# A change to a kernel

A Trainium2 kernel in raw Bass. Each change is traced through the code before it is run; then its result is given, and at the end why.

## The inputs

From the reference program:

~~~python
kernel_name = 'mk_gps_d1_gnn_r8_7c1fde'
~~~

The reference program's inputs, by name, type and shape:

~~~text
x: float32 [2500, 512]
src: int32 [40000]
dst: int32 [40000]
edge_type_10: int32 [40000]
edge_weight: float32 [40000]
L0_gnn_Wq: float32 [2, 512, 512]
L0_gnn_bq: float32 [2, 512]
L0_gnn_Wk: float32 [2, 512, 512]
L0_gnn_bk: float32 [2, 512]
L0_gnn_Wv: float32 [2, 512, 512]
L0_gnn_bv: float32 [2, 512]
L0_gnn_Ws: float32 [2, 512, 512]
L0_gnn_bs: float32 [2, 512]
L0_gnn_W1: float32 [512, 1024]
L0_gnn_b1: float32 [1024]
L0_gnn_W2: float32 [1024, 512]
L0_gnn_b2: float32 [512]
L0_gnn_ln_g: float32 [512]
L0_gnn_ln_b: float32 [512]
L0_mix_W_in: float32 [512, 512]
L0_mix_b_in: float32 [512]
L0_mix_Wq: float32 [64, 32]
L0_mix_Wk: float32 [64, 32]
L0_mix_Wv: float32 [64, 64]
L0_mix_W_out: float32 [512, 512]
L0_mix_b_out: float32 [512]
L0_ffn_w_gate: float32 [1408, 512]
L0_ffn_w_up: float32 [1408, 512]
L0_ffn_w_down: float32 [512, 1408]
~~~

## The kernel

This version passes the check below. Parts that the changes do not touch are left out, as marked.

~~~python
from contextlib import ExitStack
import concourse.bass as bass
from concourse import mybir
P = 128
N = 2500
C = 512
KC = C // P
H = 8
D = C // H
E = 40000
LAYERS = 2
NT = -(-N // P)
NP = NT * P
LAST = N - (NT - 1) * P
ET = -(-E // P)
EK = -(-ET // P)
CH = 16
G = -(-(ET + NT - 1) // CH)
SLOTS = CH * G
RUN = G * P
U = 16
TURNS = SLOTS // U
# ... lines 23 to 39 left out
class Memory:
# ... lines 41 to 47 left out
    def sb(self, name, shape, dt=F32):
        return self.stack.enter_context(self.nc.sbuf_tensor(f"{self.prefix}_{name}", shape, dt))
    def ps(self, name, shape, dt=F32):
        return self.stack.enter_context(self.nc.psum_tensor(f"{self.prefix}_{name}", shape, dt))
    def sem(self, name):
        self.sems.append(self.nc.alloc_semaphore(f"{self.prefix}_{name}"))
        return self.sems[-1]
class Chain:
    def __init__(self, engine, sem, base=0):
        self.engine, self.sem, self.base, self.n = engine, sem, base, 0
    def then(self, ins):
        ins.then_inc(self.sem, 1)
        self.n += 1
    def wait(self):
        self.engine.wait_ge(self.sem, self.base + self.n)
# ... lines 63 to 66 left out
        last = pe.matmul(out, left[i], right[j], start=start and n == 0, stop=stop and n == 2)
    return last
def turns(engine, n, body):
    body(0)
    with engine.Fori(1, n) as t:
        body(t)
def turns_ahead(engine, n, body):
    body(0, False)
    with engine.Fori(1, n - 1) as t:
        body(t, False)
    body(n - 1, True)
def later(t):
    return not isinstance(t, int) or t > 0
def make_constants(nc, mem, T):
    T["ident"] = mem.sb("ident", [P, P])
    T["identb"] = mem.sb("identb", [P, P], BF16)
    T["lane"] = mem.sb("lane", [P, P])
    T["laneb"] = mem.sb("laneb", [P, P], BF16)
# ... lines 85 to 90 stand in the diff
        flip = m.ps("flip", [H, P])
        zeroed, built, masks, flipped, done = (m.sem(x) for x in ("zeroed", "built", "masks", "flipped", "done"))
        with nc.Block() as block:
            @block.gpsimd
            def _(pool):
# ... lines 96 to 101 stand in the diff
            @block.vector
            def _(vec):
                vec.wait_ge(built, 2)
                vec.tensor_copy(identb[:], ident[:]).then_inc(done, 1)
                vec.tensor_copy(laneb[:], lane[:]).then_inc(done, 1)
                vec.tensor_reduce(T["head_of"][:], ident[:].rearrange("p (c h) -> p h c", h=H), AX.X,
                                  ALU.add).then_inc(masks, 1)
                vec.tensor_reduce(T["chunk_of"][:], ident[:].rearrange("p (c h) -> p c h", h=H), AX.X,
                                  ALU.add).then_inc(masks, 1)
                vec.wait_ge(flipped, 1)
                vec.tensor_copy(T["of_head"][:], flip[:]).then_inc(done, 1)
            @block.tensor
            def _(pe):
                pe.wait_ge(masks, 2)
                pe.transpose(flip[:], T["head_of"][:], ident[:]).then_inc(flipped, 1)
def share_edges(nc, mem, T):
    T["full_at"] = mem.sb("full_at", [P, NT], I32)
# ... lines 119 to 124 stand in the diff
    T["last"] = mem.sb("last", [P, RUN], BF16)
    T["linked"] = mem.sb("linked", [H, 2 * CH, 2 * CH])
def order_edges(nc, a, T, ordered):
    with ExitStack() as stack:
        m = Memory(nc, stack, "disorder")
        R, W = 125, E // 125
        here = m.sb("here", [R, W], I32)
        after = m.sb("after", [R, W], I32)
# ... lines 133 to 135 left out
        total = m.ps("total", [P, 1])
        landed, filled, steps, counted, summed = (m.sem(s) for s in ("landed", "filled", "steps", "counted", "summed"))
        with nc.Block() as block:
            @block.gpsimd
            def _(pool):
                pool.memset(ones[:], 1.0).then_inc(filled, 1)
                pool.memset(count[:], 0.0).then_inc(filled, 1)
            @block.sync
            def _(sp):
                sp.dma_start(here[:], a["dst"].rearrange("(r w) -> r w", w=W)).then_inc(landed, 16)
                sp.dma_start(after[0:R - 1, :], a["dst"][1:E - W + 1].rearrange("(r w) -> r w", w=W)
                             ).then_inc(landed, 16)
                sp.dma_start(after[R - 1:R, 0:W - 1], a["dst"][E - W + 1:E].rearrange("(r w) -> r w", r=1)
                             ).then_inc(landed, 16)
                sp.dma_start(after[R - 1:R, W - 1:W], a["dst"][E - 1:E].rearrange("(r w) -> r w", r=1)
                             ).then_inc(landed, 16)
            @block.vector
            def _(vec):
                vec.wait_ge(landed, 64)
                vec.tensor_tensor(down[:], here[:], after[:], ALU.is_gt).then_inc(steps, 1)
                vec.wait_ge(filled, 2)
                vec.wait_ge(steps, 1)
                vec.tensor_reduce(count[0:R, :], down[:], AX.X, ALU.add).then_inc(counted, 1)
                vec.wait_ge(summed, 1)
                vec.tensor_copy(T["disorder"][:], total[:]).then_inc(steps, 1)
            @block.tensor
            def _(pe):
                pe.wait_ge(filled, 2)
                pe.wait_ge(counted, 1)
                pe.matmul(total[:], ones[:], count[:], start=True, stop=True).then_inc(summed, 1)
    with ExitStack() as stack:
# ... lines 167 to 174 left out
        before = m.sb("before", [P, P])
# ... lines 176 to 180 left out
        filled, chunk_in, tiles_in, widened, steps, placed, loads, going, sent, keyed, lower = (
            m.sem(s) for s in ("filled", "chunk_in", "tiles_in", "widened", "steps", "placed", "loads", "going",
# ... lines 183 to 185 left out
        with nc.Block() as block:
            @block.gpsimd
            def _(pool):
                with pool.If(disordered(pool)):
                    pool.memset(before[:], 1.0).then_inc(lower, 1)
# ... lines 191 to 193 left out
                    pool.affine_select(out=before[:], in_=before[:], compare_op=ALU.is_gt, fill=0.0, base=0,
                                       pattern=[[-1, P]], channel_multiplier=1).then_inc(filled, 1)
                    def turn(t):
                        pool.wait_ge(placed, t + 1)
                        pool.sem_inc(going, 1)
                        for k in range(2):
                            pool.indirect_dma_start(ordered[k], bass.IndirectOffsetOnAxis(ap=index[:, 0:1], axis=0),
                                                    load[:, k:k + 1], None).then_inc(sent, 16)
# ... lines 202 to 204 left out
            def _(sp):
                with sp.If(disordered(sp)):
                    sp.wait_ge(filled, 3)
                    for k, name in enumerate(("dst", "src")):
                        sp.dma_start(tiles[:, k, 0:ET - 1], a[name][0:(ET - 1) * P].rearrange("(t p) -> p t", p=P),
                                     allow_slow_non_contiguous=True).then_inc(tiles_in, 16)
                        sp.dma_start(tiles[0:E % P, k, ET - 1:ET],
                                     a[name][(ET - 1) * P:E].rearrange("(p o) -> p o", o=1)).then_inc(tiles_in, 16)
                    for n in range(E // CHUNK):
                        if n:
                            sp.wait_ge(widened, n)
                        sp.dma_start(wide[:], a["dst"][n * CHUNK:(n + 1) * CHUNK].partition_broadcast(P)
                                     ).then_inc(chunk_in, 16)
            @block.vector
            def _(vec):
                with vec.If(disordered(vec)):
# ... lines 221 to 230 left out
                    def turn(t):
# ... lines 232 to 251 left out
def index_edges(nc, a, T, ordered, xn_dram):
    with ExitStack() as stack:
        m = Memory(nc, stack, "index")
        raw = m.sb("raw", [P, 2, EK, P], I32)
        rows = m.sb("rows", [P, 2, EK, P])
# ... lines 257 to 269 left out
        slot = m.sb("slot", [P, SLOTS])
        part = m.sb("part", [P, 1])
        tile_of = m.sb("tile_of", [P, SLOTS])
        etile = m.sb("etile", [P, SLOTS])
        diag = m.sb("diag", [NT, 2, NT])
        begins = m.sb("begins", [NT, 2])
        begun = m.sb("begun", [NT, SLOTS])
        step_up = m.sb("step_up", [NT, P])
        step = m.sb("step", [P, SLOTS])
        pick = m.sb("pick", [P, EK, SLOTS])
        dst = m.sb("dst", [P, SLOTS])
        okl = m.sb("okl", [P, SLOTS])
        okh = m.sb("okh", [P, SLOTS])
        spread = m.sb("spread", [P, RUN])
        seg = m.sb("seg", [P, RUN])
        diff = m.sb("diff", [P, RUN])
        ends = m.sb("ends", [P, 2, CH])
        endv = m.sb("endv", [H, 2 * CH])
        neq = m.sb("neq", [H, 2 * CH, 2 * CH])
        psb = m.ps("psb", [P, NT])
        psd = m.ps("psd", [P, SLOTS])
# ... lines 291 to 296 stand in the diff
        copied, begun_done, stepped = m.sem("copied"), m.sem("begun"), m.sem("stepped")
        full = E // P - (EK - 1) * P
        rest = E % P
        flip_groups = [(g, min(4, G - g)) for g in range(0, G, 4)]
        x = m.sb("x", [P, NT, C])
        ln = LayerNorm(nc, m, GN)
        x_in = [m.sem(f"x_in{g}") for g in range(GROUPS)]
        padded, normed, stored = (m.sem(n) for n in ("padded", "normed", "stored"))
        with nc.Block() as block:
            @block.gpsimd
            def _(pool):
                ln.set_eps(pool)
                pool.memset(x[:, NT - 1, :], 0.0).then_inc(padded, 1)
                pool.memset(raw[:, 0, :, :], -1).then_inc(filled, 1)
                pool.memset(raw[:, 1, :, :], 0).then_inc(filled, 1)
                pool.memset(ones[:], 1.0).then_inc(built, 1)
                pool.iota(slot[:], [[1, SLOTS]], base=0, channel_multiplier=0,
                          allow_small_or_imprecise_dtypes=True).then_inc(built, 1)
                pool.iota(part[:], [[0, 1]], base=0, channel_multiplier=1,
                          allow_small_or_imprecise_dtypes=True).then_inc(built, 1)
            @block.sync
            def _(sp):
# ... lines 319 to 332 left out
                    for k, name in enumerate(("dst", "src")):
                        load(k, a[name])
                def rows_of(dram, g, n):
                    return dram[g * NODES:g * NODES + n * P, :].rearrange("(t p) c -> p t c", p=P)
                for g in range(GROUPS):
                    n = GN if g < GROUPS - 1 else GN - 1
# ... lines 339 to 344 stand in the diff
                sp.wait_ge(stored, 16 * GROUPS)
            @block.scalar
            def _(act):
                for g in range(GROUPS):
                    ln.root(act, g)
            @block.vector
            def _(vec):
                c = Chain(vec, step_done)
                def normalise(g):
# ... lines 354 to 356 left out
                    for n in range(GN):
                        at = x[:, g * GN + n, :]
                        ln.apply(vec, n, at, at).then_inc(normed, 1)
                vec.wait_ge(landed, 96)
                c.then(vec.tensor_scalar(rows[:, 0], raw[:, 0], 1.0, None, ALU.add))
                c.then(vec.tensor_copy(rows[:, 1], raw[:, 1]))
                c.wait()
                for d in range(NT):
                    c.then(vec.tensor_scalar(junk[:], rows[:, 0].rearrange("p k e -> p (k e)"),
# ... lines 366 to 368 left out
                vec.nop().then_inc(counted, 1)
# ... lines 370 to 396 left out
                ident = T["ident"][0:NT, 0:NT]
                c.then(vec.tensor_tensor(diag[:, 0, :], cum[0:NT, 0:NT], ident, ALU.mult))
                c.then(vec.tensor_tensor(diag[:, 1, :], dshift[0:NT, :], ident, ALU.mult))
# ... lines 400 to 402 left out
                c.then(vec.tensor_scalar(begun[:], slot[0:NT, :], begins[:, 0:1], None, ALU.is_ge))
                c.then(vec.tensor_scalar(step_up[:], ones[0:NT, :], begins[:, 1:2], None, ALU.mult))
                c.wait()
                vec.nop().then_inc(begun_done, 1)
                vec.wait_ge(stepped, 2)
                c.then(vec.tensor_scalar(tile_of[:], psd[:], -1.0, None, ALU.add))
                c.then(vec.tensor_tensor(etile[:], slot[:], pss[:], ALU.add))
# ... lines 410 to 414 left out
                for k in range(EK):
                    c.then(vec.tensor_scalar(pick[:, k, :], etile[:], -float(P * k), part[:, 0:1], ALU.add,
                                             ALU.is_equal))
                c.wait()
                vec.nop().then_inc(picked, 1)
                normalise(1)
                normalise(2)
                vec.wait_ge(placed, 2)
                c.then(vec.memset(T["local"][:, SLOTS:], -1.0))
                c.then(vec.tensor_copy(T["src"][:], pss[:]))
                c.then(vec.tensor_scalar(dst[:], psd[:], -1.0, None, ALU.add))
                c.then(vec.tensor_scalar(step[:], tile_of[:], -float(P), None, ALU.mult))
# ... lines 427 to 432 stand in the diff
                c.wait()
                c.then(vec.tensor_tensor(okl[:], okl[:], okh[:], ALU.mult))
                c.wait()
                c.then(vec.tensor_tensor(dst[:], dst[:], okl[:], ALU.mult))
                c.wait()
                for cc in range(CH):
                    c.then(vec.tensor_copy(
                        spread[:].rearrange("p (g c h) -> p g c h", c=CH, h=H)[:, :, cc, :],
# ... lines 441 to 446 stand in the diff
                    vec.tensor_copy(seg[:, g * P:(g + k) * P], pst[n % 2][:, 0:k * P]).then_inc(copied, 1)
                vec.wait_ge(copied, len(flip_groups))
                same, first, last = T["same"], T["first"], T["last"]
                c.then(vec.memset(same[:, 0:1], NEG))
                c.then(vec.memset(same[:, RUN:RUN + 1], NEG))
                c.then(vec.tensor_tensor(diff[:, 1:RUN], seg[:, 1:RUN], seg[:, 0:RUN - 1], ALU.not_equal))
                c.then(vec.tensor_scalar(first[:], seg[:], seg[:, 0:1], NEG, ALU.not_equal, ALU.mult))
# ... lines 454 to 457 left out
                vec.nop().then_inc(ends_done, 1)
# ... lines 459 to 469 left out
            def _(pe):
# ... lines 471 to 473 left out
                pe.wait_ge(begun_done, 1)
                pe.matmul(psd[:], ones[0:NT, :], begun[:], start=True, stop=True).then_inc(stepped, 1)
                pe.matmul(pss[:], step_up[:], begun[:], start=True, stop=True).then_inc(stepped, 1)
                pe.wait_ge(picked, 1)
                for k, out in ((0, psd), (1, pss)):
# ... lines 479 to 484 stand in the diff
                        pe.wait_ge(copied, n - 1)
                    for j in range(k):
                        last = pe.transpose(pst[n % 2][:, j * P:(j + 1) * P], spread[:, (g + j) * P:(g + j + 1) * P],
                                            T["ident"][:])
                    last.then_inc(turned, 1)
# ... lines 490 to 492 left out
def project_nodes(nc, a, T, layer, x_dram, enc_dram, k_dram, v_dram, base_dram):
    with ExitStack() as stack:
# ... lines 495 to 505 left out
        psT = [m.ps(f"psT{i}", [P, KC * P]) for i in range(2)]
        psP = [m.ps(f"psP{i}", [P, C]) for i in range(4)]
        w_in = [m.sem(f"w_in{i}") for i in range(RAW)]
        bias_in = m.sem("bias_in")
        w_highs, w_lows, xT_high = (m.sem(s) for s in ("w_highs", "w_lows", "xT_high"))
        x_in = [m.sem(f"x_in{b}") for b in range(2)]
        enc_in = [m.sem(f"enc_in{b}") for b in range(2)]
        kv_out = [m.sem(f"kv_out{b}") for b in range(2)]
        base_out = [m.sem(f"base_out{b}") for b in range(2)]
        turned, xT_ready, projected, ready, split, biased = (
            m.sem(s) for s in ("turned", "xT_ready", "projected", "ready", "split", "biased"))
        qp = T["q_parts"]
        T2 = NT // 2
        with nc.Block() as block:
            @block.sync
            def _(sp):
                for b in range(2):
                    sp.dma_start(x[:, b, :], x_dram[b * P:(b + 1) * P, :]).then_inc(x_in[b], 16)
                for j, n in enumerate(names):
# ... lines 525 to 530 left out
                    sp.dma_start(bias[:, j], a[f"L0_gnn_b{n}"][layer, :].partition_broadcast(P)).then_inc(bias_in, 16)
                def pair(t, end):
                    for b in range(2):
                        if not end:
                            sp.wait_ge(turned, t * 2 + b + 1)
                            sp.dma_start(x[:, b, :], x_dram[bass.ds((t * 2 + 2 + b) * P, P), :]).then_inc(x_in[b], 16)
                    for b in range(2):
                        if later(t):
                            sp.wait_ge(base_out[b], t * 16)
                        sp.dma_start(enc[:, b, :], enc_dram[bass.ds((t * 2 + b) * P, P), :]).then_inc(enc_in[b], 16)
                    for b in range(2):
                        sp.wait_ge(ready, t * 8 + b * 4 + S_ + 1)
                        sp.dma_start(base_dram[bass.ds((t * 2 + b) * P, P), :], enc[:, b, :]).then_inc(base_out[b], 16)
# ... lines 544 to 547 left out
            def _(pe):
                def flip(t, b):
                    pe.wait_ge(x_in[b], t * 16 + 16)
                    for k in range(KC):
                        last = pe.transpose(psT[b][:, k * P:(k + 1) * P], x[:, b, k * P:(k + 1) * P], T["ident"][:])
                    last.then_inc(turned, 1)
# ... lines 554 to 571 left out
            def _(act):
                def high(t, b):
                    act.wait_ge(turned, t * 2 + b + 1)
                    act.copy(xT[:, b, 0].rearrange("p k n -> p (k n)"), psT[b][:]).then_inc(xT_high, 1)
                for i in range(4 * KC):
                    act.wait_ge(w_in[i % RAW], i // RAW * 16 + 16)
                    act.copy(w[:, 0, i, :], raw[:, i % RAW, :]).then_inc(w_highs, 1)
                    if i == KC - 1:
                        high(0, 0)
                def pair(t, end):
                    for b in range(2):
                        if not (end and b):
                            high(t + b, 1 - b)
                        for j, dram in ((K_, k_dram), (V_, v_dram)):
                            act.wait_ge(ready, t * 8 + b * 4 + j + 1)
                            act.dma_start(dram[bass.ds((t * 2 + b) * P, P), :], out[:, b, j - 1, :]).then_inc(kv_out[b], 16)
# ... lines 588 to 591 left out
            def _(vec):
# ... lines 593 to 604 left out
                def pair(t, end):
                    for b in range(2):
# ... lines 607 to 620 left out
                        part = [one(qp[:, k, bass.ds(i, 1), :]) for k in range(3)]
                        vec.wait_ge(ready, t * 8 + b * 4 + Q_ + 1)
                        for k in range(2):
                            c.then(vec.tensor_scalar(part[k], q, 1.0, None, ALU.mult))
                            c.wait()
                            c.then(vec.tensor_tensor(q, q, part[k], ALU.subtract))
                            c.wait()
                        c.then(vec.tensor_scalar(part[2], q, 1.0, None, ALU.mult))
                turns_ahead(vec, T2, pair)
            @block.gpsimd
            def _(pool):
                pool.wait_ge(bias_in, 16 * 4)
                def pair(t):
                    for b in range(2):
                        pool.wait_ge(enc_in[b], t * 16 + 16)
                        pool.tensor_tensor(enc[:, b, :], enc[:, b, :], bias[:, S_, :], ALU.add).then_inc(biased, 1)
                turns(pool, T2, pair)
def gather(pool, T, t, half, bufs, index, table, landed, copied, started, freed, later_):
    h = U // 2
    if later_:
        pool.wait_ge(freed, (t - 1) * U + half * h + h)
    pool.tensor_copy(index[:, half, :], T["src"][:, bass.ds(t * U + half * h, h)]).then_inc(copied, 1)
    pool.wait_ge(copied, t * 2 + half + 1)
    pool.sem_inc(started, 1)
    for u in range(half * h, half * h + h):
        pool.indirect_dma_start(bufs[:, u, :], None, table,
                                bass.IndirectOffsetOnAxis(ap=index[:, half, u - half * h:u - half * h + 1], axis=0)
                                ).then_inc(landed[u], 16)
def node_tiles(nc, engine, T, slot, n):
    return nc.values_load_multi_w_load_instructions(T["tile_of"][0:1, bass.ds(slot, n)], engines=[engine.engine],
                                                    min_val=0, max_val=NT - 1)[1]
def score_edges(nc, a, T, layer, k_dram, scores):
    with ExitStack() as stack:
        m = Memory(nc, stack, f"score{layer}")
        h, B = U // 2, 4
# ... lines 656 to 678 stand in the diff
                    for half in range(2):
                        gather(pool, T, t, half, kbuf, index, k_dram, landed, copied, started, multiplied, later(t))
# ... lines 681 to 699 stand in the diff
                        for i in range(B):
                            u = j * B + i
                            vec.wait_ge(landed[u], t * 16 + 16)
                            vec.wait_ge(queried, t * U + u + 1)
                            vec.tensor_tensor(prod[:, j, i, :], psQ[i][:], kbuf[:, u, :],
                                              ALU.mult).then_inc(multiplied, 1)
                        vec.wait_ge(multiplied, t * U + j * B + V)
                        if later(t) and j == 0:
                            vec.wait_ge(kept, t)
                        vec.tensor_reduce(found[:, j], prod[:, j, 0:V].rearrange("p i (h d) -> p i h d", h=H), AX.X,
                                          ALU.add).then_inc(reduced, 1)
# ... lines 711 to 729 stand in the diff
                            u = j * B + i
                            d = tiles[i]
                            if later(t) or j:
                                pe.wait_ge(multiplied, t * U + u - B + 1)
                            for k in range(3):
                                last = pe.matmul(psQ[i][:], hotT[:, j % 2, i, :], one(qp[:, k, bass.ds(d, 1), :]),
                                                 start=(k == 0), stop=(k == 2))
                            last.then_inc(queried, 1)
                turns(pe, TURNS, turn)
            @block.scalar
            def _(act):
                def keep(t):
                    act.wait_ge(reduced_act, t * ACT_SUMS + ACT_SUMS)
                    act.sem_inc(looked_act, 1)
                    act.copy(of_turn(t)[:, :, V * H:B * H], found_act[:].rearrange("p j i h -> p j (i h)")
                             ).then_inc(kept_act, 1)
                def add_up(t, j):
                    if later(t) and j == 0:
                        act.wait_ge(kept_act, t)
                    for i in range(V, B):
                        act.wait_ge(multiplied, t * U + j * B + i + 1)
                        for head in range(H):
                            at = prod[:, j, i, head * D:(head + 1) * D]
                            act.activation(at, at, ACT.Copy, accum_out=found_act[:, j, i - V, head:head + 1]
# ... lines 754 to 765 stand in the diff
                            add_up(t - 1, U // B - 2 + j)
                            if j == 1:
                                keep(t - 1)
                turns(act, TURNS, turn)
                for j in range(U // B - 2, U // B):
                    add_up(TURNS - 1, j)
                keep(TURNS - 1)
def soften(nc, T, layer, scores, weights):
    with ExitStack() as stack:
        m = Memory(nc, stack, f"soft{layer}")
        near = m.sb("near", [P, G, P])
        rows = m.sb("rows", [P, RUN])
# ... lines 778 to 784 left out
        pst = [m.ps(f"pst{i}", [P, 4, P]) for i in range(2)]
        psw = [m.ps(f"psw{i}", [P, 4, P]) for i in range(2)]
        pse = m.ps("pse", [H, 2 * CH])
        psb = m.ps("psb", [P, 2 * CH])
        nearby = m.sem("nearby")
        turned, in_rows, steps, ends_done, ends_in, best_done, best_out, ready, exped, returned, stored = (
            m.sem(x) for x in ("turned", "in_rows", "steps", "ends_done", "ends_in", "best_done", "best_out", "ready",
# ... lines 792 to 795 left out
        with nc.Block() as block:
            @block.tensor
            def _(pe):
                for n, (g, k) in enumerate(parts):
# ... lines 800 to 804 left out
                    last.then_inc(turned, 1)
# ... lines 806 to 818 left out
            def _(act):
                for n, (g, k) in enumerate(parts):
                    act.copy(near[:, g:g + k, :].rearrange("p k (c h) -> p k c h", c=CH), by_g[:, g:g + k]
                             ).then_inc(nearby, 1)
                for n, (g, k) in enumerate(parts):
                    act.wait_ge(ready, n + 1)
                    act.activation(rows[:, g * P:(g + k) * P], rows[:, g * P:(g + k) * P], ACT.Exp,
                                   scale=float(D) ** -0.5).then_inc(exped, 1)
            @block.vector
            def _(vec):
                c = Chain(vec, steps)
                same, first, last = T["same"], T["first"], T["last"]
                for n, (g, k) in enumerate(parts):
                    vec.wait_ge(turned, n + 1)
# ... lines 833 to 843 left out
                vec.nop().then_inc(ends_done, 1)
# ... lines 845 to 861 left out
                for n, (g, k) in enumerate(parts):
                    s = slice(g * P, (g + k) * P)
                    vec.tensor_tensor(rows[:, s], rows[:, s], top[:, s], ALU.subtract).then_inc(ready, 1)
# ... lines 865 to 868 left out
def aggregate(nc, a, T, layer, v_dram, weights, agg, base_dram, x):
    with ExitStack() as stack:
        m = Memory(nc, stack, f"agg{layer}")
        h, B, R = U // 2, 4, 8
        vbuf = m.sb("vbuf", [P, U, C])
        index = m.sb("index", [P, 2, h], I32)
        hot = m.sb("hot", [P, U, P])
# ... lines 876 to 879 left out
        landed = [m.sem(f"landed{u}") for u in range(U)]
        copied, hots, staged, beside, weighted, summed, blank, evicted, kept, started = (
            m.sem(x) for x in ("copied", "hots", "staged", "beside", "weighted", "summed", "blank", "evicted",
                               "kept", "started"))
        base_in = m.sem("base_in")
        local = T["local"]
        parts = ((0, C // 2), (C // 2, AW))
        with nc.Block() as block:
            @block.sync
            def _(sp):
                def tile(t):
                    if later(t):
                        sp.wait_ge(weighted, t * U)
                    sp.dma_start(one(x[:, bass.ds(t, 1), :]), base_dram[bass.ds(t * P, P), :]).then_inc(base_in, 16)
                turns(sp, NT, tile)
                sp.wait_ge(base_in, 16 * NT)
            @block.gpsimd
            def _(pool):
                def turn(t):
                    for half in range(2):
                        gather(pool, T, t, half, vbuf, index, v_dram, landed, copied, started, weighted, later(t))
                turns(pool, TURNS, turn)
            @block.vector
            def _(vec):
                vec.memset(zeros[:], 0.0).then_inc(blank, 1)
                def stage(t, half):
                    if later(t):
                        vec.wait_ge(weighted, (t - 1) * U + half * h + h)
                        vec.wait_ge(beside, (t - 1) * (U // B) + (half * h + h) // B)
# ... lines 909 to 911 left out
                    vec.wait_ge(staged, t * 2 + half + 1)
                def turn(t):
                    for u in range(U):
# ... lines 915 to 918 left out
                        vec.tensor_scalar(hot[:, u, :], T["lane"][:], local[:, bass.ds(t * U + u, 1)], None,
                                          ALU.is_equal).then_inc(hots, 1)
# ... lines 921 to 932 left out
            def _(act):
                act.wait_ge(blank, 1)
                act.sem_inc(evicted, 2)
                for d in range(NT):
                    full = act.value_load(T["full_at"][0:1, d:d + 1], min_val=1, max_val=SLOTS + 1)
                    act.wait_ge(summed, full if d < NT - 1 else SLOTS + 1)
                    for e, (lo, hi) in enumerate(parts):
                        act.copy(agg[:, d, lo:hi], psA[:, d % 2, e, 0:hi - lo]).then_inc(kept, 1)
                    act.wait_ge(kept, 2 * d + 2)
                    act.copy(psA[:, d % 2, :, 0:C // 2 + H], zeros[:]).then_inc(evicted, 1)
            @block.tensor
            def _(pe):
# ... lines 945 to 950 left out
                def turn(t):
                    for u in range(U):
# ... lines 953 to 955 left out
                        pe.wait_ge(hots, t * U + u + 1)
# ... lines 957 to 965 left out
def combine(nc, a, T, layer, agg, x, out_dram):
    final = layer == LAYERS - 1
    with ExitStack() as stack:
# ... lines 969 to 973 left out
        scaled_vec, done_vec = m.sem("scaled_vec"), m.sem("done_vec")
        gb_in, steps, summed, shifted, normed, scaled, done, stored = (
            m.sem(s) for s in ("gb_in", "steps", "summed", "shifted", "normed", "scaled", "done", "stored"))
# ... lines 977 to 981 left out
        with nc.Block() as block:
            @block.sync
            def _(sp):
                if final:
                    sp.dma_start(gb[:, 0], a["L0_gnn_ln_g"].partition_broadcast(P)).then_inc(gb_in, 16)
                    sp.dma_start(gb[:, 1], a["L0_gnn_ln_b"].partition_broadcast(P)).then_inc(gb_in, 16)
                for g in range(GROUPS):
                    if not final:
                        sp.wait_ge(summed, (g + 1) * GN)
                    elif (g + 1) * GN <= ON_POOL:
                        sp.wait_ge(done, (g + 1) * GN)
                    else:
                        sp.wait_ge(done_vec, (g + 1) * GN - ON_POOL)
                    sp.dma_start(rows_of(out_dram, g), x[:, g * GN:(g + 1) * GN, :]).then_inc(stored, 16)
                sp.wait_ge(stored, 16 * GROUPS)
            @block.vector
            def _(vec):
# ... lines 999 to 1003 left out
                def add(g):
                    for t in tiles(g):
                        at = agg[:, t, 0:C].rearrange("p (h d) -> p h d", h=H)
# ... lines 1007 to 1031 left out
            def _(act):
                for g in range(GROUPS):
                    if final:
                        ln.root(act, g)
                        act.wait_ge(shifted, g + 1)
                        for n, t in enumerate(tiles(g)):
                            act.activation(x[:, t, :], x[:, t, :], ACT.Identity, bias=shift[:, g, n:n + 1],
                                           scale=ln.rstd[:, n:n + 1]).then_inc(normed, 1)
            @block.gpsimd
            def _(pool):
                if final:
                    ln.set_eps(pool)
                    pool.wait_ge(gb_in, 32)
                    for t in range(ON_POOL):
                        pool.wait_ge(normed, t + 1)
                        pool.tensor_tensor(x[:, t, :], x[:, t, :], gb[:, 0], ALU.mult).then_inc(scaled, 1)
                        pool.wait_ge(scaled, t + 1)
                        pool.tensor_tensor(x[:, t, :], x[:, t, :], gb[:, 1], ALU.add).then_inc(done, 1)
class LayerNorm:
    def __init__(self, nc, m, n, prefix="ln"):
# ... lines 1052 to 1057 left out
        self.all_st = m.sem(f"{prefix}_all_st")
        self.have_eps, self.have_st, self.have_mv, self.have_std, self.have_rstd = (
            m.sem(x) for x in (f"{prefix}_have_eps", f"{prefix}_have_st", f"{prefix}_have_mv", f"{prefix}_have_std", f"{prefix}_have_rstd"))
    def set_eps(self, engine):
        engine.memset(self.eps[:], EPS).then_inc(self.have_eps, 1)
    def stats(self, vec, row, turn=0):
        for t in range(self.n):
            vec.bn_stats(self.st[:, t, :], row(t)).then_inc(self.have_st, 1)
        vec.wait_ge(self.have_st, (turn + 1) * self.n)
# ... lines 1067 to 1069 left out
    def root(self, act, turn=0):
        if isinstance(turn, int) and turn == 0:
            act.wait_ge(self.have_eps, 1)
        act.wait_ge(self.have_mv, (turn + 1) * self.n)
        act.activation(self.std[:], self.mv[:, :, 1], ACT.Sqrt, bias=self.eps[:, 0:1]).then_inc(self.have_std, 1)
    def scale(self, vec, turn=0):
        vec.wait_ge(self.have_std, turn + 1)
        vec.reciprocal(self.rstd[:], self.std[:]).then_inc(self.have_rstd, 1)
        vec.wait_ge(self.have_rstd, turn + 1)
        vec.wait_ge(self.have_mv, (turn + 1) * self.n)
    def apply(self, vec, t, out, in_):
        return vec.tensor_scalar(out, in_, self.mv[:, t, 0:1], self.rstd[:, t:t + 1], ALU.subtract, ALU.mult)
def turn_group(pe, T, tile, psT, turned, free, wait_free):
    for n in range(GN):
        if wait_free(n) is not None:
            pe.wait_ge(free, wait_free(n))
        for k in range(KC):
            last = pe.transpose(psT[n % 2][:, k, :], tile[:, n, k * P:(k + 1) * P], T["ident"][:])
        last.then_inc(turned, 1)
def node_mlp(nc, a, T, y_dram, enc_dram, qT, folded, x3_dram, y3_dram):
    with ExitStack() as stack:
# ... lines 1091 to 1107 left out
        psT = [m.ps(f"psT{i}", [P, KC, P]) for i in range(2)]
# ... lines 1109 to 1111 left out
        w_in = [m.sem(f"w_in{i}") for i in range(RAW)]
        b_in, w_highs, w_lows, x_in, x_biased, mixed, enc_mixed, x3_out, y3_out, enc_used = (
            m.sem(s) for s in ("b_in", "w_highs", "w_lows", "x_in", "x_biased", "mixed", "enc_mixed", "x3_out", "y3_out",
                               "enc_used"))
        q_in, q_free, b1_in, b_sum, yres_biased = (m.sem(s) for s in ("q_in", "q_free", "b1_in", "b_sum", "yres_biased"))
# ... lines 1117 to 1130 left out
        with nc.Block() as block:
# ... lines 1132 to 1177 left out
            def _(pe):
                def flip(g, n):
                    if n == 0:
                        pe.wait_ge(y_in, g * 16 + 16)
                    if later(g) or n >= 2:
                        pe.wait_ge(yT_in, g * GN + n - 1)
                    for k in range(KC):
                        last = pe.transpose(psT[n % 2][:, k, :], y[:, n, k * P:(k + 1) * P], T["ident"][:])
                    last.then_inc(turned, 1)
# ... lines 1187 to 1338 left out
def project_slices(nc, a, T, xn_dram, qT, folded):
    with ExitStack() as stack:
# ... lines 1341 to 1362 left out
        psT = [m.ps(f"psT{i}", [P, KC, P]) for i in range(2)]
# ... lines 1364 to 1371 left out
        with nc.Block() as block:
            @block.gpsimd
            def _(pool):
                pool.memset(wqkv[:], 0.0).then_inc(s["zeroed"], 1)
                pool.memset(ones[:], 1.0).then_inc(s["ones_in"], 1)
                pool.memset(vall[:, :, :, 4 * D:VW], 1.0).then_inc(s["ones_in"], 1)
                pool.memset(kmax[:], -3e38).then_inc(s["ones_in"], 1)
                pool.memset(kv[:], 0.0).then_inc(s["ones_in"], 1)
# ... lines 1380 to 1401 left out
            def _(pe):
                def flip(g):
                    pe.wait_ge(s["x_in"], g * 16 + 16)
                    turn_group(pe, T, x, psT, s["turned"], s["xT_in"], lambda n: g * GN + n - 1 if n >= 2 else None)
# ... lines 1406 to 1475 left out
            def _(act):
# ... lines 1477 to 1485 left out
                def group(g, end):
# ... lines 1487 to 1492 left out
                    for n in range(GN):
                        act.wait_ge(s["projected"], g * GN + n + 1)
                        ps = psQ[n % 2]
# ... lines 1496 to 1565 left out
                    vec.tensor_scalar(kdiag[:, e, :], T["ident"][:], ktop[:, e:e + 1], None, ALU.mult
                                      ).then_inc(s["ktopped"], 1)
# ... lines 1568 to 1588 left out
def quantise_weights(nc, a, T, W):
    with ExitStack() as stack:
# ... lines 1591 to 1597 left out
        half = m.sb("half", [P, 3, n_groups])
        psT = [m.ps(f"psT{i}", [P, 4, P]) for i in range(4)]
        landed = [[m.sem(f"landed{i}_{q}") for q in range(pieces)] for i in range(3)]
        steps, sized, signed, chosen, ready, turned, taken, lows = (
# ... lines 1602 to 1607 left out
        with nc.Block() as block:
            @block.sync
            def _(sp):
                for i, (src, ro, co, _t) in enumerate(sources):
                    if i >= 2:
                        sp.wait_ge(turned, (i - 1) * batches)
                    for q in range(pieces):
                        sp.dma_start(w[:, i % 2].rearrange("p (r c) e -> p r c e", r=ro)[:, cuts[i][q]:cuts[i][q + 1]],
                                     src[:, cuts[i][q]:cuts[i][q + 1]]).then_inc(landed[i][q], 16)
            @block.scalar
            def _(act):
# ... lines 1619 to 1626 left out
                def take(i):
                    flat = sources[i][3][:].rearrange("p c r -> p (c r)")
# ... lines 1629 to 1640 left out
            def _(vec):
# ... lines 1642 to 1662 left out
                flat = [W["downT"][:, part].rearrange("p c r -> p (c r)") for part in range(2)]
                for b in range(batches):
                    n = 2 * batches + b
                    at = slice(b * 4 * P, (b + 1) * 4 * P)
# ... lines 1667 to 1670 left out
            def _(pool):
                for i in range(3):
                    for q, at in enumerate(piece[i]):
                        pool.wait_ge(signed, i * pieces + q + 1)
                        pool.wait_ge(chosen, i * pieces + q + 1)
                        pool.tensor_tensor(w[:, i % 2, at], w[:, i % 2, at], mag[:, i % 2, at],
                                           ALU.mult).then_inc(ready, 1)
            @block.tensor
            def _(pe):
                for i, (_s, ro, co, _t) in enumerate(sources):
                    pe.wait_ge(ready, (i + 1) * pieces)
                    wv = w[:, i % 2].rearrange("p (r c) e -> p r c e", r=ro)
                    for b in range(batches):
                        n = i * batches + b
                        if n >= 4:
                            pe.wait_ge(taken, n - 3)
                        if n >= 2 * batches + 4:
                            pe.wait_ge(lows, n - 2 * batches - 3)
                        for j in range(4):
                            cc, rr = divmod(b * 4 + j, ro)
                            last = pe.transpose(psT[n % 4][:, j, :], wv[:, rr, cc, :], T["ident"][:])
                        last.then_inc(turned, 1)
def gated_ffn(nc, a, T, W, x3_dram, y3_dram, out):
    with ExitStack() as stack:
# ... lines 1695 to 1702 left out
        psT = [m.ps(f"psT{i}", [P, KC, P]) for i in range(2)]
# ... lines 1704 to 1713 left out
        def before(g, f):
            return g * FK + (f - 1 if f else 0)
        with nc.Block() as block:
# ... lines 1717 to 1736 left out
            def _(pe):
                def flip(g, n):
                    if n == 0:
                        pe.wait_ge(y_in, g * 16 + 16)
                    if later(g) or n >= 2:
                        pe.wait_ge(yT_in, g * GN + n - 1)
                    for k in range(KC):
                        last = pe.transpose(psT[n % 2][:, k, :], y[:, n, k * P:(k + 1) * P], T["ident"][:])
                    last.then_inc(turned, 1)
# ... lines 1746 to 1828 left out
            def _(vec):
# ... lines 1830 to 1835 left out
                def add(g, f, j):
                    s = (g * FK + f) * 2 + j
                    for k in range(2, KC):
                        half = sums[:, f % 2, j, k - 2, :]
# ... lines 1840 to 1878 left out
def gps_layer(nc, a, out):
    with ExitStack() as whole:
        kept = Memory(nc, whole, "kept")
        T = {}
        xn, k, v, base, x1, y1, x3, y3 = (nc.dram_tensor(n, (NP, C), F32).ap() for n in (
# ... lines 1884 to 1895 left out
                        T["q_parts"] = Memory(nc, queries, f"layer{layer}").sb("q_parts", [P, 3, NT, C], BF16)
# ... lines 1897 to 1910 left out
        W = {"gateT": kept.sb("gateT", [P, KC, FFN], F32R), "upT": kept.sb("upT", [P, KC, FFN], F32R),
# ... lines 1912 to 1929 left out
~~~

## The check

Each version is built for the chip and then run in the instruction-level simulator with its race detector on. The run must end, and the outputs must be finite and agree with the reference within bounds. A version can fail by a data race, a semaphore race, a deadlock, NaN or inf, wrong values, a read of memory that it has not written, or a refusal by the build. The simulator fills memory that was never written with NaN and refuses most reads of bytes that still belong to an earlier tile.

## Change 1, to the kernel above

~~~diff
--- before.py
+++ after.py
@@ -85,6 +85,7 @@
     T["head_of"] = mem.sb("head_of", [P, H])
     T["of_head"] = mem.sb("of_head", [H, P])
     T["chunk_of"] = mem.sb("chunk_of", [P, CH])
+    T["part"] = mem.sb("part", [P, 1])
     ident, identb, lane, laneb = T["ident"], T["identb"], T["lane"], T["laneb"]
     with ExitStack() as stack:
         m = Memory(nc, stack, "const")
@@ -96,6 +97,8 @@
                 pool.memset(ident[:], 0.0).then_inc(zeroed, 1)
                 pool.iota(lane[:], [[1, P]], base=0, channel_multiplier=0,
                           allow_small_or_imprecise_dtypes=True).then_inc(built, 1)
+                pool.iota(T["part"][:], [[0, 1]], base=0, channel_multiplier=1,
+                          allow_small_or_imprecise_dtypes=True).then_inc(done, 1)
                 pool.wait_ge(zeroed, 1)
                 pool.affine_select(out=ident[:], in_=ident[:], compare_op=ALU.not_equal, fill=1.0, base=0,
                                    pattern=[[-1, P]], channel_multiplier=1).then_inc(built, 1)
@@ -119,6 +122,7 @@
     T["tile_of"] = mem.sb("tile_of", [P, SLOTS], I32)
     T["local"] = mem.sb("local", [P, SLOTS + U // 2])
     T["disorder"] = mem.sb("disorder", [P, 1], I32)
+    T["local_rows"] = nc.dram_tensor("local_rows", (SLOTS, P), BF16).ap()
     T["src"] = mem.sb("src", [P, SLOTS], I32)
     T["same"] = mem.sb("same", [P, RUN + 1], BF16)
     T["first"] = mem.sb("first", [P, RUN], BF16)
@@ -291,6 +295,10 @@
         pss = m.ps("pss", [P, SLOTS])
         pse = m.ps("pse", [H, 2 * CH])
         pst = [m.ps(f"pst{i}", [P, 4 * P]) for i in range(2)]
+        psl = m.ps("psl", [P, 3, P])
+        local_rows = m.sb("local_rows", [P, 3, P], BF16)
+        localised, flat, kept_rows, rows_out = (m.sem(x) for x in ("localised", "flat", "kept_rows", "rows_out"))
+        blocks = [(b, min(P, SLOTS - b * P)) for b in range(-(-SLOTS // P))]
         landed, filled, built, step_done, counted, summed, picked, placed, spread_done, turned, ends_done, ends_sum \
             = (m.sem(x) for x in ("landed", "filled", "built", "steps", "counted", "summed", "picked", "placed",
                                   "spread", "turned", "ends", "ends_sum"))
@@ -339,6 +347,10 @@
                     sp.dma_start(x[:, g * GN:g * GN + n, :], rows_of(a["x"], g, n)).then_inc(x_in[g], 16)
                 sp.wait_ge(padded, 1)
                 sp.dma_start(x[0:LAST, NT - 1, :], a["x"][(NT - 1) * P:N, :]).then_inc(x_in[GROUPS - 1], 16)
+                sp.wait_ge(kept_rows, len(blocks))
+                for b, n in blocks:
+                    sp.dma_start(T["local_rows"][b * P:b * P + n, :], local_rows[0:n, b, :]).then_inc(rows_out, 16)
+                sp.wait_ge(rows_out, 16 * len(blocks))
                 for g in range(GROUPS):
                     sp.wait_ge(normed, (g + 1) * GN)
                     sp.dma_start(rows_of(xn_dram, g, GN), x[:, g * GN:(g + 1) * GN, :]).then_inc(stored, 16)
@@ -427,6 +439,7 @@
                 c.wait()
                 c.then(vec.tensor_tensor(T["local"][:, 0:SLOTS], dst[:], step[:], ALU.add))
                 c.wait()
+                vec.nop().then_inc(localised, 1)
                 c.then(vec.tensor_scalar(okl[:], T["local"][:, 0:SLOTS], 0.0, None, ALU.is_ge))
                 c.then(vec.tensor_scalar(okh[:], T["local"][:, 0:SLOTS], float(P), None, ALU.is_lt))
                 c.then(vec.tensor_scalar(dst[:], dst[:], 1.0, None, ALU.add))
@@ -441,6 +454,9 @@
                         dst[:, cc * G:(cc + 1) * G].rearrange("p (g o) -> p g o", o=1).to_broadcast([P, G, H])))
                 c.wait()
                 vec.nop().then_inc(spread_done, 1)
+                vec.wait_ge(flat, 1)
+                for b, n in blocks:
+                    vec.tensor_copy(local_rows[0:n, b, :], psl[0:n, b, :]).then_inc(kept_rows, 1)
                 normalise(3)
                 for n, (g, k) in enumerate(flip_groups):
                     vec.wait_ge(turned, n + 1)
@@ -479,6 +495,10 @@
                     for b in range(EK):
                         last = pe.matmul(out[:], rows[:, k, b, :], pick[:, b, :], start=(b == 0), stop=(b == EK - 1))
                     last.then_inc(placed, 1)
+                pe.wait_ge(localised, 1)
+                for b, n in blocks:
+                    last = pe.transpose(psl[0:n, b, :], T["local"][:, b * P:b * P + n], T["ident"][:])
+                last.then_inc(flat, 1)
                 pe.wait_ge(spread_done, 1)
                 for n, (g, k) in enumerate(flip_groups):
                     if n >= 2:
@@ -656,23 +676,36 @@
         V = 2
         kbuf = m.sb("kbuf", [P, U, C])
         index = m.sb("index", [P, 2, h], I32)
-        hot = m.sb("hot", [P, U, P], BF16)
+        rows = m.sb("rows", [P, 2, h * P], BF16)
         hotT = m.sb("hotT", [P, 2, B, P], BF16)
         prod = m.sb("prod", [P, U // B, B, C])
         found = m.sb("found", [P, U // B, V, H])
         found_act = m.sb("found_act", [P, U // B, B - V, H])
-        psT = [m.ps(f"psT{i}", [P, B, P], BF16) for i in range(2)]
         psQ = [m.ps(f"psQ{i}", [P, C]) for i in range(B)]
         landed = [m.sem(f"landed{u}") for u in range(U)]
-        copied, hots, turned, hotT_ready, queried, multiplied, reduced, kept = (
-            m.sem(x) for x in ("copied", "hots", "turned", "hotT_ready", "queried", "multiplied", "reduced", "kept"))
+        copied, hotT_ready, queried, multiplied, reduced, kept = (
+            m.sem(x) for x in ("copied", "hotT_ready", "queried", "multiplied", "reduced", "kept"))
+        rows_in = [m.sem(f"rows_in{half}") for half in range(2)]
         started, reduced_act, kept_act, looked, looked_act = (
             m.sem(x) for x in ("started", "reduced_act", "kept_act", "looked", "looked_act"))
-        qp, local = T["q_parts"], T["local"]
+        qp = T["q_parts"]
+        J = U // B
         ACT_SUMS = U // B * (B - V) * H
         def of_turn(t):
             return scores[:, bass.ds(t * U * H, U * H)].rearrange("p (j w) -> p j w", j=U // B)
         with nc.Block() as block:
+            @block.sync
+            def _(sp):
+                def turn(t):
+                    for half in range(2):
+                        if later(t):
+                            sp.wait_ge(hotT_ready, (t - 1) * J + (half + 1) * J // 2)
+                        sp.dma_start(rows[:, half, :].rearrange("p (u e) -> p u e", u=h),
+                                     T["local_rows"][bass.ds(t * U + half * h, h), :].partition_broadcast(P)
+                                     ).then_inc(rows_in[half], 16)
+                turns(sp, TURNS, turn)
+                for half in range(2):
+                    sp.wait_ge(rows_in[half], 16 * TURNS)
             @block.gpsimd
             def _(pool):
                 def turn(t):
@@ -681,19 +714,22 @@
                 turns(pool, TURNS, turn)
             @block.vector
             def _(vec):
-                def one_hot(slot, u, sem_value=None):
-                    if sem_value is not None:
-                        vec.wait_ge(turned, sem_value)
-                    vec.tensor_scalar(hot[:, u, :], T["laneb"][:], local[:, bass.ds(slot, 1)], None,
-                                      ALU.is_equal).then_inc(hots, 1)
-                for u in range(h):
-                    one_hot(u, u)
-                def turn(t):
-                    for j in range(U // B):
-                        for u in range(j * B + h, j * B + h + B):
-                            before = t * (U // B) + j + 2 - U // B + 1
-                            first = u % B == 0
-                            one_hot(t * U + u, u % U, before if first and (later(t) or u >= U) else None)
+                def one_hots(t, j):
+                    batch = t * J + j
+                    if j % (J // 2) == 0:
+                        vec.wait_ge(rows_in[j // (J // 2)], t * 16 + 16)
+                    if later(t) or j >= 2:
+                        vec.wait_ge(queried, batch * B - B)
+                    at = (j % (J // 2)) * B * P
+                    vec.tensor_scalar(hotT[:, j % 2].rearrange("p i e -> p (i e)"), rows[:, j // (J // 2), at:at + B * P],
+                                      T["part"][:, 0:1], None, ALU.is_equal).then_inc(hotT_ready, 1)
+                one_hots(0, 0)
+                def turn(t, end):
+                    for j in range(J):
+                        if j < J - 1:
+                            one_hots(t, j + 1)
+                        elif not end:
+                            one_hots(t + 1, 0)
                         if later(t):
                             vec.wait_ge(reduced_act, (t - 1) * ACT_SUMS + (j + 1) * (B - V) * H)
                             vec.sem_inc(looked, 1)
@@ -711,19 +747,12 @@
                     vec.wait_ge(reduced, t * (U // B) + U // B)
                     vec.tensor_scalar(of_turn(t)[:, :, 0:V * H], found[:].rearrange("p j i h -> p j (i h)"),
                                       1.0, None, ALU.mult).then_inc(kept, 1)
-                turns(vec, TURNS, turn)
+                turns_ahead(vec, TURNS, turn)
             @block.tensor
             def _(pe):
-                def flip(batch, j):
-                    pe.wait_ge(hots, batch * B + B)
-                    for i in range(B):
-                        last = pe.transpose(psT[j % 2][:, i, :], hot[:, (j * B + i) % U, :], T["identb"][:])
-                    last.then_inc(turned, 1)
-                flip(0, 0)
                 def turn(t):
                     for j in range(U // B):
                         batch = t * (U // B) + j
-                        flip(batch + 1, j + 1)
                         tiles = node_tiles(nc, pe, T, t * U + j * B, B)
                         pe.wait_ge(hotT_ready, batch + 1)
                         for i in range(B):
@@ -754,12 +783,6 @@
                                            ).then_inc(reduced_act, 1)
                 def turn(t):
                     for j in range(U // B):
-                        batch = t * (U // B) + j
-                        act.wait_ge(turned, batch + 1)
-                        if later(t) or j >= 2:
-                            act.wait_ge(queried, batch * B - B)
-                        act.copy(hotT[:, j % 2].rearrange("p i e -> p (i e)"),
-                                 psT[j % 2][:].rearrange("p i e -> p (i e)")).then_inc(hotT_ready, 1)
                         if j >= 2:
                             add_up(t, j - 2)
                         elif later(t):
~~~

### Trace

1. The diff, hunk by hunk.
   - Constants: new SBUF `T["part"]` [128,1]; a pool iota fills it and increments `done`.
   - `share_edges`: new DRAM tensor `T["local_rows"]`, (SLOTS, 128) BF16.
   - `index_edges` declarations: PSUM `psl` [128,3,128], SBUF `local_rows` BF16, semaphores `localised`, `flat`, `kept_rows`, `rows_out`, list `blocks`.
   - Index sync: waits for `kept_rows`, stores the blocks, waits for `rows_out`.
   - Index vector: a nop increments `localised`; later it waits on `flat` and copies `psl` to `local_rows`.
   - Index tensor: transposes of `T["local"]` into `psl`.
   - `score_edges`: `hot`, `psT`, `hots` and `turned` go; `rows` and `rows_in` come. Sync loads rows by broadcast, vector writes `hotT`, the flips on PE and the copies on ACT go.

2. Numbers. N = 2500 gives NT = 20. E = 40000 gives ET = 313 and EK = 3. G = ceil(332/16) = 21, SLOTS = 336, TURNS = 21, U = 16, B = 4, J = 4, h = 8. `blocks` is (0,128), (1,128), (2,80), covering 336 exactly.

3. `T["part"]`. The iota has the form already used for `part` in `index_edges`, so partition p gets p. Does the extra increment disturb a wait? The vector waits `built` at 2, fed by the lane iota and the `affine_select`; the new iota feeds `done`, on which no printed line waits. Its reader is in a later block of `score_edges`, behind several `nc.Block()` ends. `identb` and `T["of_head"]`, also only counted on `done`, cross the same block ends.

4. PSUM of the index phase. `psl` takes 3·128·4 = 1536 bytes, inside one 2 KiB bank. Existing: `psb`, `psd`, `pss`, `pse` and two `pst` of 2048 bytes. At one bank each the sum becomes 7 of the 8 that the Trainium skill's PSUM page gives. Could `psl` share a bank with `pst`, which PE writes while vector reads `psl`? Each `pst` is a full bank and is declared before `psl`, while `psl` is last, so it falls after them.

5. The transposes. `pe.transpose(psl[0:n, b, :], T["local"][:, b*P:b*P+n], T["ident"][:])` takes [128,n] to [n,128], the shape relation of the existing `flip` transpose. All three operands are fp32, as `sb` and `ps` default to F32. The last block reads columns 256 to 335, below the 344 of `local`, and writes partitions 0 to 79; the copy reads `psl[0:80, 2, :]` only. No unwritten PSUM is read. Nothing accumulates there, so cleared written bits do not matter.

6. Order around `localised`. The line before the nop is `c.wait()`, after `c.then(...T["local"][:, 0:SLOTS]...)`, so the write has completed when the nop issues. The skill warns that a nop's increment is no completion signal by itself; here the wait in front supplies completion. The later printed uses of `local` on vector, `okl` and `okh`, only read. The memset of `local[:, SLOTS:]` touches columns 336 onward.

7. Is there a cycle among PE, vector and sync? PE waits `localised`, then increments `flat`, then waits `spread_done`. Vector increments `localised`, then `spread_done`, and only then waits `flat`. Sync waits `kept_rows` at 3 after it has issued all `x` loads, so `normalise(0)` to `normalise(3)` have their inputs coming; the `normed` waits come afterwards and vector waits on nothing from the stores. Sync lines 319 to 332 are left out, but the edge loads there precede. No cycle.

8. Stores. `kept_rows` reaches 3 by three copies on one in-order engine. The three DMAs go to rows 0–127, 128–255, 256–335 and `rows_out` is awaited at 48. DRAM is complete before the block ends. SBUF and DRAM are both BF16, so the sync queue casts nothing.

9. Does BF16 change the match? `local` is an integer difference. Values 0 to 127 are exact. Values from 128 upward round to no less than 128 and negatives stay negative, so neither can equal a partition number. Unfilled slots have dst −1 and stay negative.

10. Sync loads in `score_edges`. Destination `rows[:, half, :]` viewed [128,8,128]; source rows t·16 + half·8, 8 of them, broadcast. Half 1 of the last turn reads 20·16+8 through 335, in bounds. Reuse: half 0 of turn t waits `hotT_ready` ≥ (t−1)·4+2, half 1 waits (t−1)·4+4. For t = 1 these are 2 and 4: batches 0,1 read half 0 and batches 2,3 read half 1. Only one DMA per `rows_in[half]` is in flight, since the next one needs a one-hot that already waited for the former. The final wait is 16·21.

11. Vector `one_hots`. Batch 0: `rows_in[0]` ≥ 16, columns 0 to 511. Batch 1: columns 512 to 1023, no wait needed, as j = 0 waited. Batch 2: `rows_in[1]` ≥ 16 and `queried` ≥ 4, all of batch 0, which used `hotT[:, 0]`. Batch 4, called at t = 0, j = 3: `rows_in[0]` ≥ 32 and `queried` ≥ 12, all of batch 2. Batch 80 is issued at t = 19, and at t = 20 `end` stops a batch 84. The slot is t·16 + j·4 + i, matching `tiles` loaded at `t * U + j * B`. `hotT[p,i,e]` is one where the local node equals p, which is the required lhsT.

12. Can vector block PE? Before `one_hots` for batch b+1 it needs `queried` ≥ 4b, meaning batch b−1, whose `queried` values vector already met before multiplying. PE for batch b needs `hotT_ready` ≥ b+1, issued before vector starts batch b, and `multiplied` of batch b−1, also issued earlier. Sync's turn t+1 half 0 needs 4t+2 one-hots, met before vector asks for it. No cycle arises, including at t = 19 and 20.

13. Removed waits. ACT lost `turned` and `queried`; both guarded the copy from `psT` to `hotT`. `add_up` keeps its own `multiplied` wait and vector still waits `reduced_act` before rewriting `prod`. Vector lost `turned`, which guarded `hot`, now gone. PE lost `hots`; it still waits `hotT_ready` before reading `hotT`.

14. Legality and space. `tensor_scalar` takes bf16 [128,512] and an fp32 [128,1] scalar, the same dtype mix as the removed one-hot. `rows` is 2·1024·2 = 4096 bytes, as was `hot` (16·128·2). The index phase grows by 768 bytes; its total cannot be formed. Score PSUM shrinks by two tensors. `partition_broadcast` is applied to a two-dimensional, dynamically offset AP, where printed uses are one-dimensional; the Trainium skill does not say more, and a source may repeat under its DMA page.

15. Weighing. No fault was met. The riskiest new access is the reload of `rows` under vector's reads, closed by `sp.wait_ge(hotT_ready, (t - 1) * J + (half + 1) * J // 2)` and, on the other side, by `vec.wait_ge(rows_in[j // (J // 2)], t * 16 + 16)`. The remaining doubt is the builder's acceptance of the broadcast AP. The version is expected to pass.

Verdict before the run: it passes the check (chance of passing: 88 in 100).

### Result

The version passed the check. It also gave the right result on a Trainium2 chip.

## Why change 1 passed

A near version read memory that it had not written, or went out of bounds:

~~~text
RuntimeError: Attempt to read data for psum tensor index_psl (id: 9) accessed memory that's partially uninitialized
~~~

From that version to this one:

~~~diff
--- before.py
+++ after.py
@@ -348,5 +348,5 @@
                 sp.wait_ge(padded, 1)
                 sp.dma_start(x[0:LAST, NT - 1, :], a["x"][(NT - 1) * P:N, :]).then_inc(x_in[GROUPS - 1], 16)
-                sp.wait_ge(kept_rows, 1)
+                sp.wait_ge(kept_rows, len(blocks))
                 for b, n in blocks:
                     sp.dma_start(T["local_rows"][b * P:b * P + n, :], local_rows[0:n, b, :]).then_inc(rows_out, 16)
@@ -456,6 +456,6 @@
                 vec.nop().then_inc(spread_done, 1)
                 vec.wait_ge(flat, 1)
-                vec.tensor_copy(local_rows[:].rearrange("p b e -> p (b e)"), psl[:].rearrange("p b e -> p (b e)")
-                                ).then_inc(kept_rows, 1)
+                for b, n in blocks:
+                    vec.tensor_copy(local_rows[0:n, b, :], psl[0:n, b, :]).then_inc(kept_rows, 1)
                 normalise(3)
                 for n, (g, k) in enumerate(flip_groups):
~~~

The easiest place to break was the short last block. `blocks` is (0,128), (1,128), (2,80), because SLOTS = 336. The loop with `pe.transpose(psl[0:n, b, :], ...)` therefore fills all 128 partitions of `psl` for blocks 0 and 1, but only partitions 0 to 79 of block 2. Partitions 80 to 127 of that block, 48 × 128 fp32 values, are never written.

The line that keeps this right is `vec.tensor_copy(local_rows[0:n, b, :], psl[0:n, b, :])`, which reads exactly what each transpose wrote. The stores `local_rows[0:n, b, :]` take the same rows.

The near version copied `psl[:]` whole in one instruction, and the simulator stopped with "psum tensor index_psl" being "partially uninitialized". The message names the tensor, and that copy is its only printed reader. The rule comes from the check, which fails a read of memory that the run has not written.

The semaphore count goes with the copies: three of them increment `kept_rows` to 3, and `kept_rows` is waited at `len(blocks)` = 3. The near version waited for 1 with its single copy, so that pairing was consistent. Three copies with a wait for 1 would leave two copies unordered against the stores (not run).

The trace in hindsight. The forecast was right. Step 5 decided it: it set the write to partitions 0 to 79 against the read `psl[0:80, 2, :]`, which is exactly where the near version failed, though step 15 ranked a different access as riskiest. Step 4 rested on a guess: one bank per tensor, and that `psl` "falls after" `pst`, are allocator behaviour that is not printed. Step 7 leaned on left-out lines for the edge loads and for `normalise(0)`. The passing run shows no deadlock and no race that the detector reports. It also settles step 14's doubt, since the build accepts the broadcast access pattern. The chip's right result is a separate observation.

To carry over. When a change cuts a row into 128-wide blocks through PSUM, compare the partitions that the short last block's transpose writes with those that its copy reads, and the number of copies with the wait on them.
